# A change to a kernel

A Trainium2 kernel in raw Bass. Each change is traced through the code before it is run; then its result is given, and at the end why.

## The kernel

This version passes the check below. Parts that the changes do not touch are left out, as marked.

~~~python
from contextlib import ExitStack
import concourse.bass as bass
from concourse import mybir
ALU = mybir.AluOpType
ACT = mybir.ActivationFunctionType
F32 = mybir.dt.float32
F32R = mybir.dt.float32r
U8 = mybir.dt.uint8
I32 = mybir.dt.int32
P = 128
EPS = 1e-5
PAD = 1e30
QUERY_SCALE = (-0.25, 0.25)
def build(nc, d, out):
    B, L, D = d["x"].shape
    H = d["L0_cond_torus_scale"].shape[0]
    F = d["L0_cond_W1"].shape[1]
    HD = D // H
    TT = L // P
    DC = D // P
    FCH = F // P
    HG = 4
    G = H // HG
    SLOT = P // HG
    TERMS = ((0, 0), (0, 1), (1, 0))
    HROWS = len(TERMS) * HD
    MASK_AT = 2 * HROWS
    KROWS = MASK_AT + 1
    UNITS = 2 * H
    HALF = L // 2
# ... lines 31 to 33 left out
    EARLY = L - P
    PEAK_AT = KROWS
    ALL_ROWS = KROWS + 4
    ROWS_LOADED = 4 * 16
    STORED = 2 * len(TERMS) * 16
    N = 2 * B
    DENSE = 3
    assert HD == 16 and TT == 4 and DC == 2 and G == 4 and FCH == 8
    FIRST = {0: [("v", 0)], 1: [("v", 1)], 2: [("t3", 0), ("t3", 1)], 4: [("v", 2)], 5: [("v", 3), ("t1", 0)],
             6: [("t1", 1)], 7: [("wout", 0)], 8: [("wout", 1)], 9: [("wout", 2)], 10: [("wout", 3)],
             11: [("qk", 0)], 12: [("qk", 1)], 13: [("qk", 2)], 14: [("qk", 3)], 15: [("t2", 0), ("t2", 1)],
             17: [("up", 0), ("up", 1), ("up", 2), ("up", 3)], 21: [("up", 4), ("up", 5), ("up", 6), ("up", 7)],
             27: [("down", 0)], 30: [("down", 1)], 32: [("down", 2)], 35: [("down", 3)]}
    STEPS = UNITS + 5
    FIRST_DOWN = {25: (0, 2), 26: (2, 5), 27: (5, 8), 28: (8, 12), 29: (12, 14), 30: (14, 17), 31: (17, 20),
# ... lines 49 to 59 left out
    ANY = {0: [("v", 0), ("v", 1)], 1: [("t3", 0), ("t3", 1)], 2: [("v", 2), ("v", 3)], 3: [("t1", 0), ("t1", 1)],
# ... lines 61 to 64 left out
    ANY_DOWN = {25 + n: (4 * n, 4 * n + 4) for n in range(FCH)}
    ANY_NORM = {2: ("norm", 1), 8: ("stats", 0), 10: ("norm", 0)}
    ATTEND = 7
    OUT = 8
    TOKENS = 9
# ... lines 70 to 83 stand in the diff
        for n in range(N):
            order += listed(FIRST if n < B else second, n)
# ... lines 86 to 92 left out
    with ExitStack() as ctx:
        def sb(name, shape, dt=F32):
            return ctx.enter_context(nc.sbuf_tensor(name, shape, dt))
# ... lines 96 to 99 left out
        def dram(name, shape, dt=F32):
            return nc.dram_tensor(name, shape, dt, kind="Internal").ap()
        x_mid = dram("x_mid", (B, L, D))
        qk_rows = dram("qk_rows", (N, 2, H, HROWS, L))
        mod_rows = dram("mod_rows", (B, 4 * D))
        flags = dram("flags", (1, 1), I32)
        score = ctx.enter_context(nc.psum_tensor("score", [P, 2, L], F32))
        score_bank = [score[:, i, :] for i in range(2)]
        pair_scores = score[:, :, :].rearrange("p a b -> p (a b)").rearrange("p (t a k) -> p t a k", t=TT, a=2)
        turned_bank = [ps(f"turned{i}") for i in range(2)]
        pv_bank = ps("pv")
        token_bank = pv_bank[:, HALF:L]
        dense_bank = [ps(f"dense{i}") for i in range(DENSE)]
        w_qkv = sb("w_qkv", [P, 2, DC, 3 * D], F32R)
        w_out = sb("w_out", [P, 2, DC, D], F32R)
        w_up = sb("w_up", [P, 2, DC, F], F32R)
        w_down = sb("w_down", [P, FCH, D])
        up_bias = sb("up_bias", [P, FCH])
        down_bias = sb("down_bias", [P, D])
        out_bias = sb("out_bias", [P, D])
        ident = sb("ident", [P, P])
# ... lines 121 to 128 stand in the diff
            return shifted[:, i, :, :].rearrange("p a (c n) -> p (a c) n", n=D)
        x_in_t = sb("x_in_t", [P, TT, D])
        x_res = sb("x_res", [P, TT, D])
# ... lines 132 to 139 left out
        qk_high = sb("qk_high", [P, 4, L], F32R)
        qk_low = sb("qk_low", [P, 4, L], F32R)
        q_rows = sb("q_rows", [ALL_ROWS, G, HG // 2, L], F32R)
        k_rows = sb("k_rows", [ALL_ROWS, 2, HG // 2, 2, L], F32R)
        v_ext = sb("v_ext", [P, TT, H, SLOT])
        bias = sb("bias", [P, 2, 2, L])
# ... lines 146 to 152 left out
        hidden = sb("hidden", [P, FCH, L])
# ... lines 154 to 164 left out
        mask_neg = sb("mask_neg", [1, L], F32R)
        mask_col = sb("mask_col", [P, TT], U8)
        mask_colf = sb("mask_colf", [P, TT])
# ... lines 168 to 176 stand in the diff
        early_any = sb("early_any", [1, 1])
        early_flag = sb("early_flag", [1, 1], I32)
        cond_t = sb("cond_t", [P, DC, B])
# ... lines 180 to 193 stand in the diff
                 "early_ready", "early_turned", "flag_step", "flag_ready", "mod_stored", "flag_stored",
                 "x_loaded", "res_loaded", "mask_loaded", "mask_ready", "col_loaded", "col_ready", "vmask_ready",
                 "mod_loaded", "halves_stored0", "halves_stored1", "base_free", "group0_loaded", "group1_loaded", "few0_loaded", "few1_loaded", "few2_loaded", "few3_loaded",
# ... lines 197 to 224 left out
        def used(piece, n):
            return s[f"dense_used{place(piece, n) % DENSE}"]
# ... lines 227 to 231 left out
        def piece_read(eng, piece, n):
            eng.wait_ge(s[f"dense_used{place(piece, n) % DENSE}"], place(piece, n) // DENSE + 1)
        def piece_ready(eng, piece, n):
            eng.wait_ge(s["dense_ready"], place(piece, n) + 1)
        def halves_ready(eng, name, n):
            if n < B and name != "t3":
                eng.wait_ge(s[name + "_low"], DC * n + DC)
            else:
                for c in range(DC):
# ... lines 241 to 258 stand in the diff
        @block.sync
        def _(sp):
            def load_x(m):
                if m >= B:
                    sp.wait_ge(s["y_stored"], 16 * (m - B + 1))
                src = d["x"][m] if m < B else x_mid[m - B]
                sp.dma_start(x_in_t[:, :, :], src.rearrange("(t p) n -> p t n", p=P)).then_inc(s["x_loaded"], 16)
# ... lines 266 to 276 left out
            def load_mask(m):
                rows = d["mask_BxS_bf1"] if m < B else d["mask_BxS_bk0"]
                sp.dma_start(mask_row[:, :], rows[m % B:m % B + 1, :]).then_inc(s["mask_loaded"], 16)
                if m >= B:
                    with nc.allow_non_contiguous_dma(reason="the mask laid on partitions"):
                        sp.dma_start(mask_col[:, :], rows[m - B].rearrange("(t p) -> p t", p=P))\
                            .then_inc(s["col_loaded"], 16)
            def store_half(m, c):
                piece_read(sp, ("qk", c), m)
                heads = slice(H // 2 * (c // 2), H // 2 * (c // 2) + H // 2)
                for r, term in enumerate(TERMS):
                    src = (qk_high, qk_low)[term[c % 2]]
                    sp.dma_start(qk_rows[m, c % 2, heads, HD * r:HD * r + HD, :], src[:, c, :].bitcast(F32))\
                        .then_inc(s[f"halves_stored{c // 2}"], 16)
            def load_few(m, g):
# ... lines 292 to 297 left out
                sp.dma_start(q_rows[0:MASK_AT, g, :, :].bitcast(F32),
                             qk_rows[m, 0, heads, :, :].rearrange("(h a) r n -> (a r) h n", a=2)).then_inc(loaded, 16)
                for a in range(2):
                    sp.dma_start(k_rows[HROWS * a:HROWS * a + HROWS, g % 2, :, a, key_slot(g)].bitcast(F32),
                                 qk_rows[m, 1, heads, :, L - P:L].rearrange("(h a) r n -> a r h n", a=2)[a])\
                        .then_inc(loaded, 16)
# ... lines 304 to 310 stand in the diff
                if m > 0 or g > 1:
                    sp.wait_ge(s["scores_ready"], TILES * m + TILES // G * (g - 1))
                loaded = s[f"group{g % 2}_loaded"]
                heads = slice(HG * g, HG * (g + 1))
                sp.dma_start(q_rows[0:MASK_AT, g % 2, :, :].bitcast(F32),
                             qk_rows[m, 0, heads, :, :].rearrange("(h a) r n -> (a r) h n", a=2)).then_inc(loaded, 16)
                for a in range(2):
                    sp.dma_start(k_rows[HROWS * a:HROWS * a + HROWS, g % 2, :, a, :].bitcast(F32),
                                 qk_rows[m, 1, heads, :, :].rearrange("(h a) r n -> a r h n", a=2)[a])\
                        .then_inc(loaded, 16)
                sp.dma_start(k_rows[MASK_AT:KROWS, g % 2, :, :, :].rearrange("p h a n -> p (h a) n").bitcast(F32),
                             mask_neg[:, :].bitcast(F32).unsqueeze(1).broadcast_to([1, HG, L])).then_inc(loaded, 16)
# ... lines 323 to 331 left out
            def store_y(m):
# ... lines 333 to 342 left out
                dst = x_mid[m] if m < B else out[m - B]
# ... lines 344 to 395 stand in the diff
                if n == B:
# ... lines 397 to 423 left out
                if n == B:
                    store_y(B - 1)
                    piece_read(sp, ("up", FCH - 1), B - 1)
                    piece_read(sp, ("up", FCH - 2), B - 1)
# ... lines 428 to 434 stand in the diff
            def turn(n):
# ... lines 436 to 440 left out
                if n > 0:
                    if n > 1:
                        sp.wait_ge(s["y_ready"], n - 1)
                    if n == 1:
                        sp.wait_ge(s["mod_stored"], 16)
# ... lines 446 to 462 left out
                if n < B:
                    load_group(n, 3)
# ... lines 465 to 470 stand in the diff
                    load_group(n + 1, 1)
# ... lines 472 to 481 left out
                if n == B:
                    store_y(B - 1)
                    piece_read(sp, ("up", FCH - 1), B - 1)
                    piece_read(sp, ("up", FCH - 2), B - 1)
# ... lines 486 to 492 stand in the diff
                    load_res(N - 1)
# ... lines 494 to 498 left out
        def _(pool):
# ... lines 500 to 530 left out
            def mask(m):
                pool.wait_ge(s["mask_loaded"], 16 * m + 16)
                pad = -PAD if m < B else PAD
                pool.tensor_scalar(mask_neg[:, :], mask_row[:, :], pad, -pad,
                                   ALU.mult, ALU.add).then_inc(s["mask_ready"], 1)
                pool.wait_ge(s["mask_ready"], m + 1)
            def value_mask(m):
# ... lines 538 to 541 left out
                pool.tensor_copy(v_ext[:, :, :, HD], mask_colf[:, :].unsqueeze(2).broadcast_to([P, TT, H]))\
# ... lines 543 to 548 stand in the diff
                    pool.wait_ge(s["res_loaded"], 16 * m + 16)
# ... lines 550 to 556 left out
            def prologue():
                pool.memset(ident[:, :], 0.0).then_inc(s["pool_consts"], 1)
                pool.memset(minus_half[:, :], -0.5).then_inc(s["pool_consts"], 1)
                pool.wait_ge(s["pool_consts"], 1)
# ... lines 561 to 574 stand in the diff
                    for t in range(TT):
# ... lines 576 to 612 left out
            def turn(n):
                if short(n):
                    short_turn(n)
                    return
                if n < B:
                    make_bias(n, 0)
                    make_bias(n, 1)
                    for k in range(UNITS):
                        subtract_max(n, k)
                        if k + 2 < UNITS and not bias_by_act(k + 2):
                            make_bias(n, k + 2)
                        if k == 2 and n + 1 < B:
                            inverse_std(n + 1, 0)
                        if k == 11 and n > 0:
                            inverse_std(n - 1, 1)
                        if k in ADD_BIAS and n > 0:
                            add_bias(n - 1, ADD_BIAS[k])
                        if k == 18:
                            pool.wait_ge(s["bias_ready"], 24 * n + k + 3 - (k + 3) // 4)
                            mask(n + 1)
                    if n + 1 == B:
                        value_mask(B)
                    return
                back(n - 1)
                if n + 1 < N:
                    mask(n + 1)
                    value_mask(n + 1)
                if n > B:
                    inverse_std(n - 1, 1)
# ... lines 642 to 653 left out
        def _(pe):
# ... lines 655 to 661 left out
            def transposes(bank, src, c):
                for t in range(TT):
                    mm = pe.transpose(bank[:, P * t:P * t + P], src[:, t, P * c:P * c + P], ident[:, :])
                return mm
            def down_chunks(m, first, last):
                for i, c in (divmod(x, FCH) for x in range(first, last)):
                    piece = ("down", i)
# ... lines 669 to 675 stand in the diff
                                   w_down[:, c, :], start=(c == 0), stop=(c == FCH - 1))
                    if c == FCH - 1:
                        mm.then_inc(s["dense_ready"], 1)
            def dense(piece, m):
# ... lines 680 to 682 left out
                bank = bank_of(piece, m)
# ... lines 684 to 690 stand in the diff
                        pe.wait_ge(s["x_loaded"], 16 * m + 16)
                elif name == "qk" and i == 0:
# ... lines 693 to 696 left out
                elif name == "wout" and i == 0:
                    pe.wait_ge(s["out_split"], part)
# ... lines 699 to 704 left out
                elif name == "up" and i == 0:
# ... lines 706 to 712 stand in the diff
                    mm = products(bank[:, :], [(halves(w_qkv, c, slice(col, col + P)), halves(feat_a, c, every))
                                               for c in range(DC)])
                elif name == "v":
                    mm = products(bank[:, 0:D], [(halves(feat_a, c, tokens), halves(w_qkv, c, slice(2 * D, 3 * D)))
# ... lines 717 to 806 left out
            def attend_heads(n, g):
# ... lines 808 to 810 left out
                pe.wait_ge(s["probs_ready"], TILES * n + TT * HG * (g + 1))
# ... lines 812 to 816 left out
                mm.then_inc(s["probs_used"], 2)
            def heads_to_tokens(n, g):
                pe.wait_ge(s["head_out_ready"], GQ * n + 2 * g + 2)
                for t in range(TT):
# ... lines 821 to 854 stand in the diff
                        attended = p >= 5 and p % 2 == 1
                        if 2 <= p < 2 + H // 2:
# ... lines 857 to 898 left out
        def _(act):
            def take_high(wide, raw, loaded, high, part):
                act.wait_ge(s[loaded], 16 * part)
                act.activation(wide[:, 0, :, :], raw, ACT.Copy).then_inc(s[high], 1)
            def take_qkv_high(c):
                act.wait_ge(s["wqkv_loaded"], 48)
# ... lines 905 to 911 stand in the diff
                if name in ("t1", "t2", "t3"):
                    high = (feat_a if name == "t1" else feat_m)[:, 0, i, :]
                    if m < B and name != "t3":
                        if name == "t1":
                            if m == 0 and i == 0:
# ... lines 917 to 923 stand in the diff
                        act.activation(high, feat_tmp[:, i, :], ACT.Copy).then_inc(s[name + "_high"], 1)
                    else:
                        act.activation(high, bank[:, :], ACT.Copy).then_inc(s[name + "_high"], 1)
                elif name == "qk":
# ... lines 928 to 930 left out
                    act.activation(qk_high[:, i, :], bank[:, :], ACT.Copy,
                                   scale=QUERY_SCALE[m // B] if i % 2 == 0 else 1.0).then_inc(s["qk_high"], 1)
                elif name == "v":
# ... lines 934 to 937 left out
                    act.activation(v_ext[:, i, :, 0:HD], bank[:, 0:D].rearrange("p (h e) -> p h e", h=H),
                                   ACT.Copy, scale=1.0 if m < B else mask_colf[:, i:i + 1])\
# ... lines 940 to 946 stand in the diff
                h = HG * (u // 8) + u % 4
# ... lines 948 to 950 left out
                act.activation(bias[:, u % 2, :, :], dist[:, 2 * half:2 * half + 2, :], ACT.Copy,
                               scale=scale[:, h:h + 1]).then_inc(s["act_bias_ready"], 1)
            def exps(n, u):
                if u == 0 and n > 0:
                    act.wait_ge(s["probs_used"], GQ * n)
                elif u >= RING and (u - RING) % HG == 0:
                    act.wait_ge(s["probs_used"], GQ * n + (u - RING) // HG + 1)
# ... lines 958 to 981 left out
            def normalize(m):
                act.wait_ge(s["norm_shift_ready"], m - B + 1)
                act.wait_ge(s["y_stored"], 16 * m)
                for t in range(TT):
                    ins = act.activation(x_norm[:, t, :], branches[1][:, t, :], ACT.Identity,
                                         scale=rstd[:, 1, t:t + 1], bias=norm_shift[:, t:t + 1])
                ins.then_inc(s["normed"], 1)
            def take_heads_out(n, g):
                act.wait_ge(s["probs_used"], GQ * n + 2 * g + 2)
# ... lines 991 to 1009 stand in the diff
                if short(n):
# ... lines 1011 to 1030 left out
                for k in range(STEPS):
# ... lines 1032 to 1036 left out
                        exps(n, k - 1)
                    if n < B and k + 2 < UNITS and bias_by_act(k + 2):
# ... lines 1039 to 1044 stand in the diff
                for gq in range(GQ):
                    if OUT + 4 * gq >= STEPS:
# ... lines 1047 to 1056 left out
        def _(dve):
            def take_low(wide, raw, high, split, part):
                dve.wait_ge(s[high], part)
                dve.tensor_tensor(wide[:, 1, :, :], raw, wide[:, 0, :, :].bitcast(F32), ALU.subtract)\
                    .then_inc(s[split], 1)
# ... lines 1062 to 1124 left out
            def first_norm(what, i, m):
                if i == 0 and what == "stats":
                    dve.wait_ge(s["x_loaded"], 16 * m + 16)
                    norm_stats(m, 0, x_in_t)
                elif i == 0:
                    if m > 2:
                        dve.wait_ge(s["y_stored"], 16 * (m - 2))
                    norm_apply(m, 0, x_in_t)
                elif what == "stats":
                    last_tiles_read("wout", m)
                    norm_stats(m, 1, x_res)
                else:
                    if m + 2 < B:
                        piece_ready(dve, ("t1", DC - 1), m + 2)
                    else:
                        dve.wait_ge(s["y_stored"], 16 * m)
                    norm_apply(m, 1, x_res)
            def second_norm(what, i, m, tiles=range(TT)):
                if what == "stats":
                    last_tiles_read(("wout", "down")[i], m)
# ... lines 1145 to 1169 left out
            def dense(piece, m):
                name, i = piece
                bank = bank_of(piece, m)
                if name in ("t1", "t2", "t3"):
# ... lines 1174 to 1178 left out
                    else:
                        dve.tensor_tensor(feat[:, 1, i, :], bank[:, :], feat[:, 0, i, :].bitcast(F32),
                                          ALU.subtract).then_inc(used(piece, m), 1)
                elif name == "qk":
                    dve.wait_ge(s["qk_high"], 4 * m + i + 1)
                    dve.scalar_tensor_tensor(out=qk_low[:, i, :], in0=bank[:, :],
# ... lines 1185 to 1194 stand in the diff
                        tile_stats(piece, m, 0)
                elif name == "down":
# ... lines 1197 to 1203 stand in the diff
                    dst, other = (x_norm, x_res[:, i, :]) if m < B else \
                        (branches[1] if short(m) else branch, down_bias[:, :])
                    dve.tensor_tensor(dst[:, i, :], other, bank[:, 0:D], ALU.add).then_inc(used(piece, m), 1)
# ... lines 1207 to 1209 left out
                        last_tiles_read("down", m)
# ... lines 1211 to 1267 left out
            def divide_heads(n, g):
# ... lines 1269 to 1272 left out
                dve.reciprocal(inv_sum[:, :, :], heads[:, :, :, HD]).then_inc(s["inv_ready"], 2)
# ... lines 1274 to 1278 left out
            def prologue():
# ... lines 1280 to 1327 stand in the diff
                        for piece, m in pieces(HEADS, 3 * p, n):
# ... lines 1329 to 1356 left out
                for k in range(STEPS):
# ... lines 1358 to 1368 left out
                    if n >= B and k in ANY_NORM:
# ... lines 1370 to 1372 left out
                        elif n == B and i == 0:
# ... lines 1374 to 1379 stand in the diff
                    if DIVIDE + 4 * gq >= STEPS:
# ... lines 1381 to 1425 left out
~~~

## The check

Each version is built for the chip and then run in the instruction-level simulator with its race detector on. The run must end, and the outputs must be finite and agree with the reference within bounds. A version can fail by a data race, a semaphore race, a deadlock, NaN or inf, wrong values, a read of memory that it has not written, or a refusal by the build. The simulator fills memory that was never written with NaN and refuses most reads of bytes that still belong to an earlier tile.

## Change 1, to the kernel above

~~~diff
--- before.py
+++ after.py
@@ -70,14 +70,24 @@
     DIVIDE = 10
     TURN = 2
     FRONT = ("t1", "qk")
+    MODULATION = {19: [("ada", 0)], 20: [("ada", 1)], 22: [("ada", 2)]}
+    SPLIT_AT = 29
+    VECTORS = ("L0_cond_bt", "L0_cond_ln1_g", "L0_cond_ln1_b", "L0_cond_ln2_g", "L0_cond_ln2_b", "L1_cond_ada1_b",
+               "L0_cond_b1")
+    TIME, LN1, LN2, ADA1, UP = 0, 2, 4, 6, 7
+    VECTOR_ROWS = 11
     BACK = ("t3", "wout", "t2", "up", "down")
     def bias_by_act(u):
         return u % 4 == 3
     def pass_of(piece, n):
+        if piece[0] == "ada":
+            return 0 if n == 0 else None
         m = n - 1 if piece[0] in BACK else n + 1 if piece[0] in FRONT else n
         return m if 0 <= m < N else None
     def listed(table, n):
         return [(p, pass_of(p, n)) for k in sorted(table) for p in table[k] if pass_of(p, n) is not None]
+    for k, added in MODULATION.items():
+        FIRST[k] = FIRST.get(k, []) + added
     PLACE = []
     for second in (HEADS, ANY):
         order = listed(FIRST, -1)
@@ -121,8 +131,7 @@
         minus_half = sb("minus_half", [P, TT])
         scale = sb("scale", [P, H])
         dist = sb("dist", [P, TT, L])
-        ln1_gb = sb("ln1_gb", [P, 2, DC])
-        ln2_gb = sb("ln2_gb", [P, 2, DC])
+        columns = sb("columns", [P, DC, VECTOR_ROWS])
         ab = sb("ab", [P, 2, DC, B])
         shifted = sb("shifted", [P, 3, 2, L])
         def shifted_rows(i):
@@ -168,9 +177,9 @@
         staged = probs[:, :, :, :].rearrange("p a b c -> p (a b c)")
         raw_qkv = staged[:, 0:6 * D].rearrange("p (c n) -> p c n", c=DC)
         raw_qkv_2 = [rows[:, :, :].rearrange("p a b -> p (a b)")[:, 0:3 * D] for rows in (x_norm, attn)]
-        raw_out = [staged[:, 6 * D:8 * D].rearrange("p (c n) -> p c n", c=DC),
+        raw_out = [hidden[:, 4, :].rearrange("p (c n) -> p c n", c=DC),
                    dist[:, 0, :].rearrange("p (c n) -> p c n", c=DC)]
-        raw_up = [staged[:, 8 * D:16 * D].rearrange("p (c n) -> p c n", c=DC),
+        raw_up = [hidden[:, 0:4, :].rearrange("p a b -> p (a b)").rearrange("p (c n) -> p c n", c=DC),
                   bias[:, :, :, :].rearrange("p c a b -> p c (a b)")]
         all_masks = sb("all_masks", [B, EARLY], U8)
         early_max = sb("early_max", [B, 1])
@@ -180,14 +189,17 @@
         cond_g = sb("cond_g", [P, DC, B])
         u_t = sb("u_t", [P, DC, B])
         tp = sb("tp", [P, 4, B])
-        bt_col = sb("bt_col", [P, 4])
-        ada1_col = sb("ada1_col", [P, DC])
         w_t = attn[:, :, :].rearrange("p a b -> p (a b)").rearrange("p (c n) -> p c n", c=DC)
         ada1 = x_res[:, 0:2, :]
         ada2 = hidden[:, 0:6, :].rearrange("p a b -> p (a b)").rearrange("p (c n) -> p c n", c=DC)
-        ada = shifted[0:B, :, :, :].rearrange("p a b c -> p (a b c)")[:, 0:6 * D]
+        ada = w_down[0:B, :, :].rearrange("p a b -> p (a b)")[:, 0:6 * D]
+        vectors = x_res[0:VECTOR_ROWS, 2, :]
+        cond = x_res[0:B, 3, :]
+        vectors_bank = pv_bank[:, 32:32 + DC * VECTOR_ROWS].rearrange("p (c r) -> p c r", c=DC)
+        cond_bank = pv_bank[:, 0:DC * B].rearrange("p (c b) -> p c b", c=DC)
         mod_out = x_res[0:B, :, :].rearrange("p a b -> p (a b)")
-        names = ("cond_loaded", "wqkv_loaded", "dist_loaded", "rest_loaded", "wout_loaded", "wup_loaded",
+        names = ("cond_loaded", "cond_turned", "cond_copied", "vectors_loaded", "vectors_turned", "columns_ready",
+                 "wt_loaded", "ada1_loaded", "part_stored", "zeros_set", "wqkv_loaded", "dist_loaded", "rest_loaded", "wout_loaded", "wup_loaded",
                  "down_loaded", "ada_loaded", "masks_loaded", "qkv_high", "out_high", "up_high",
                  "qkv_split", "out_split", "up_split", "pool_consts", "ones_set", "value_ones", "cond_ready", "tp_ready",
                  "ab_ready", "ab_step", "ada1_ready", "silu_ready", "ada_ready", "ada_step", "mod_ready",
@@ -241,18 +253,16 @@
                     piece_read(eng, (name, c), n)
         def run(eng, prologue, turn, epilogue):
             prologue()
-            for n in range(B):
-                turn(n)
             eng.wait_ge(s["flag_stored"], 16)
             flag = eng.value_load(flags[0:1, 0:1], min_val=0, max_val=1)
             with eng.If(flag > 0):
                 chosen["any"] = 1
-                for n in range(B, N):
+                for n in range(N):
                     turn(n)
                 epilogue()
                 chosen["any"] = 0
             with eng.Else():
-                for n in range(B, N):
+                for n in range(N):
                     turn(n)
                 epilogue()
         block = ctx.enter_context(nc.Block())
@@ -304,7 +314,10 @@
                 sp.dma_start(k_rows[MASK_AT:KROWS, g % 2, :, :, key_slot(g)].rearrange("p h a n -> p (h a) n").bitcast(F32),
                              mask_neg[:, L - P:L].bitcast(F32).unsqueeze(1).broadcast_to([1, HG, P])).then_inc(loaded, 16)
             def load_group(m, g):
-                sp.wait_ge(s[f"halves_stored{g // 2}"], STORED * (m + 1))
+                if m == 0 and g == 0:
+                    sp.wait_ge(s["part_stored"], STORED)
+                else:
+                    sp.wait_ge(s[f"halves_stored{g // 2}"], STORED * (m + 1))
                 if g == 2:
                     sp.sem_inc(s["base_free"], 1)
                 sp.wait_ge(s["mask_ready"], m + 1)
@@ -344,52 +357,53 @@
                 sp.dma_start(dst.rearrange("(t p) n -> p t n", p=P), src[:, :, :]).then_inc(s["y_stored"], 16)
             def load(dst, src, loaded):
                 sp.dma_start(dst, src).then_inc(s[loaded], 16)
-            def load_down(pre, down, up_b, down_b):
+            def load_down(pre, down, down_b):
                 load(w_down[:, :, :], d[pre + down].rearrange("(c p) n -> p c n", p=P), "down_loaded")
-                load(up_bias[:, :], d[pre + up_b].rearrange("(c p) -> p c", p=P), "down_loaded")
                 load(down_bias[:, :], d[pre + down_b].unsqueeze(0).broadcast_to([P, D]), "down_loaded")
             def prologue():
-                with nc.allow_non_contiguous_dma(reason="small vectors laid on partitions"):
-                    load_x(0)
-                    load_mask(0)
-                    load(cond_t[:, 0, :], d["cond_1024"][:, 0:P].rearrange("b p -> p b"), "cond_loaded")
-                    load(cond_t[:, 1, :], d["cond_1024"][:, P:D].rearrange("b p -> p b"), "cond_loaded")
-                    load(w_t, d["L0_cond_Wt"].rearrange("(c p) n -> p c n", p=P), "cond_loaded")
-                    load(bt_col[:, :], d["L0_cond_bt"].rearrange("(c p) -> p c", p=P), "cond_loaded")
-                    load(ln1_gb[:, 0, :], d["L0_cond_ln1_g"].rearrange("(c p) -> p c", p=P), "cond_loaded")
-                    load(ln1_gb[:, 1, :], d["L0_cond_ln1_b"].rearrange("(c p) -> p c", p=P), "cond_loaded")
-                    load(raw_qkv, d["L0_cond_Wqkv"].rearrange("(c p) n -> p c n", p=P), "wqkv_loaded")
-                    load(scale[:, :], d["L0_cond_torus_scale"].unsqueeze(0).broadcast_to([P, H]), "dist_loaded")
-                    load(dist[:, :, :], d["L0_cond_torus_dist"][0].rearrange("(t p) k -> p t k", p=P), "dist_loaded")
-                    load(ada1, d["L1_cond_ada1_w"].rearrange("(c p) n -> p c n", p=P), "ada_loaded")
-                    load(ada1_col[:, :], d["L1_cond_ada1_b"].rearrange("(c p) -> p c", p=P), "ada_loaded")
-                    load(ada2, d["L1_cond_ada2_w"].rearrange("(c p) n -> p c n", p=P), "ada_loaded")
-                    load(ada, d["L1_cond_ada2_b"].unsqueeze(0).broadcast_to([B, 6 * D]), "ada_loaded")
-                    load(all_masks[:, :], d["mask_BxS_bk0"][:, 0:EARLY], "masks_loaded")
-                    load(ln2_gb[:, 0, :], d["L0_cond_ln2_g"].rearrange("(c p) -> p c", p=P), "rest_loaded")
-                    load(ln2_gb[:, 1, :], d["L0_cond_ln2_b"].rearrange("(c p) -> p c", p=P), "rest_loaded")
-                    load(out_bias[:, :], d["L1_cond_proj_b"].unsqueeze(0).broadcast_to([P, D]), "rest_loaded")
-                    load(raw_out[0], d["L0_cond_Wout"].rearrange("(c p) n -> p c n", p=P), "wout_loaded")
-                    load(raw_up[0], d["L0_cond_W1"].rearrange("(c p) n -> p c n", p=P), "wup_loaded")
-                    load_down("L0_cond_", "W2", "b1", "b2")
+                load(cond, d["cond_1024"], "cond_loaded")
+                load_x(0)
+                load(w_t, d["L0_cond_Wt"].rearrange("(c p) n -> p c n", p=P), "wt_loaded")
+                load(raw_qkv, d["L0_cond_Wqkv"].rearrange("(c p) n -> p c n", p=P), "wqkv_loaded")
+                load(all_masks[:, :], d["mask_BxS_bk0"][:, 0:EARLY], "masks_loaded")
+                load_mask(0)
+                load(scale[:, :], d["L0_cond_torus_scale"].unsqueeze(0).broadcast_to([P, H]), "dist_loaded")
+                load(ada1, d["L1_cond_ada1_w"].rearrange("(c p) n -> p c n", p=P), "ada1_loaded")
+                load(dist[:, :, :], d["L0_cond_torus_dist"][0].rearrange("(t p) k -> p t k", p=P), "dist_loaded")
+                sp.wait_ge(s["flag_ready"], 1)
+                sp.dma_start(flags, early_flag[:, :]).then_inc(s["flag_stored"], 16)
                 x_free(0)
                 load_x(1)
-                store_half(0, 0)
-                store_half(0, 1)
-                sp.wait_ge(s["ones_set"], 2)
+                piece_read(sp, ("qk", 0), 0)
+                for r, term in enumerate(TERMS):
+                    sp.dma_start(qk_rows[0, 0, 0:HG, HD * r:HD * r + HD, :],
+                                 (qk_high, qk_low)[term[0]][0:HG * HD, 0, :].bitcast(F32)).then_inc(s["part_stored"], 16)
+                sp.wait_ge(s["ones_set"], 1)
+                sp.wait_ge(s["zeros_set"], 1)
                 load_group(0, 0)
+                for c in range(2):
+                    for r, term in enumerate(TERMS):
+                        src = (qk_high, qk_low)[term[c]]
+                        sp.dma_start(qk_rows[0, c, HG:2 * HG, HD * r:HD * r + HD, :],
+                                     src[HG * HD:2 * HG * HD, c, :].bitcast(F32)).then_inc(s["halves_stored0"], 16)
+                load_group(0, 1)
                 store_half(0, 2)
                 store_half(0, 3)
-                load_group(0, 1)
-                sp.wait_ge(s["mod_ready"], 1)
-                sp.dma_start(mod_rows, mod_out).then_inc(s["mod_stored"], 16)
-                sp.wait_ge(s["flag_ready"], 1)
-                sp.dma_start(flags, early_flag[:, :]).then_inc(s["flag_stored"], 16)
+                load(ada2, d["L1_cond_ada2_w"].rearrange("(c p) n -> p c n", p=P), "ada_loaded")
+                load(ada, d["L1_cond_ada2_b"].unsqueeze(0).broadcast_to([B, 6 * D]), "ada_loaded")
                 for a in range(2):
                     for x in range(2):
                         at = PEAK_AT + 2 * a + x
                         sp.dma_start(k_rows[at:at + 1, :, :, a, :].bitcast(F32),
                                      q_rows[MASK_AT:KROWS, 0:2, :, :].bitcast(F32)).then_inc(s["row_ones"], 16)
+                load(out_bias[:, :], d["L1_cond_proj_b"].unsqueeze(0).broadcast_to([P, D]), "rest_loaded")
+            def load_rest():
+                piece_ready(sp, ("ada", 2), 0)
+                load(raw_out[0], d["L0_cond_Wout"].rearrange("(c p) n -> p c n", p=P), "wout_loaded")
+                load(raw_up[0], d["L0_cond_W1"].rearrange("(c p) n -> p c n", p=P), "wup_loaded")
+                sp.wait_ge(s["mod_ready"], 1)
+                sp.dma_start(mod_rows, mod_out).then_inc(s["mod_stored"], 16)
+                load_down("L0_cond_", "W2", "b2")
             def short_turn(n):
                 sp.wait_ge(s["halves_stored1"], STORED * (n + 1))
                 sp.sem_inc(s["base_free"], 1)
@@ -428,7 +442,8 @@
                     piece_ready(sp, ("down", TT - 1), B - 1)
                     sp.wait_ge(s["bias_added"], TT * B)
                     with nc.allow_non_contiguous_dma(reason="small vectors laid on partitions"):
-                        load_down("L1_cond_", "fc2_w", "fc1_b", "fc2_b")
+                        load_down("L1_cond_", "fc2_w", "fc2_b")
+                        load(up_bias[:, :], d["L1_cond_fc1_b"].rearrange("(c p) -> p c", p=P), "down_loaded")
                 if n + 1 < N:
                     load_few(n + 1, 2)
                     load_few(n + 1, 3)
@@ -465,6 +480,8 @@
                     next_mask(n + 1)
                     for c in range(4):
                         store_half(n + 1, c)
+                    if n == 0:
+                        load_rest()
                     load_group(n + 1, 0)
                     if n > 0:
                         store_y(n - 1)
@@ -486,7 +503,8 @@
                     piece_ready(sp, ("down", TT - 1), B - 1)
                     sp.wait_ge(s["bias_added"], TT * B)
                     with nc.allow_non_contiguous_dma(reason="small vectors laid on partitions"):
-                        load_down("L1_cond_", "fc2_w", "fc1_b", "fc2_b")
+                        load_down("L1_cond_", "fc2_w", "fc2_b")
+                        load(up_bias[:, :], d["L1_cond_fc1_b"].rearrange("(c p) -> p c", p=P), "down_loaded")
             def epilogue():
                 store_y(N - 2)
                 if not short(N - 1):
@@ -543,6 +561,7 @@
                     .then_inc(s["vmask_ready"], 1)
             def add_bias(m, t):
                 pool.wait_ge(s["norm_ready1"], m + 1)
+                pool.wait_ge(s["down_loaded"], 32)
                 pool.tensor_tensor(x_res[:, t, :], x_res[:, t, :], down_bias[:, :], ALU.add).then_inc(s["bias_added"], 1)
             def add_shift(m, i):
                 if i == 0:
@@ -561,14 +580,10 @@
                 pool.affine_select(out=ident[:, :], in_=ident[:, :], compare_op=ALU.not_equal, fill=1.0, base=0,
                                    pattern=[[-1, P]], channel_multiplier=1).then_inc(s["pool_consts"], 1)
                 pool.wait_ge(s["pool_consts"], 3)
+                pool.memset(q_rows[MASK_AT:ALL_ROWS, :, :, :].bitcast(F32), 1.0).then_inc(s["ones_set"], 1)
                 mask(0)
                 inverse_std(0, 0)
-                pool.memset(q_rows[MASK_AT:ALL_ROWS, :, :, :].bitcast(F32), 1.0).then_inc(s["ones_set"], 1)
-                pool.wait_ge(s["ones_set"], 1)
-                pool.memset(k_rows[:, :, :, :, :].bitcast(F32), 0.0).then_inc(s["ones_set"], 1)
-                pool.wait_ge(s["ones_set"], 2)
                 pool.wait_ge(s["dist_loaded"], 32)
-                pool.wait_ge(s["down_loaded"], 48)
             def back(m):
                 if m < B:
                     inverse_std(m, 1)
@@ -669,7 +684,7 @@
                     if i == 0 and c == 0:
                         for last_up in range(DENSE):
                             piece_read(pe, ("up", FCH - 1 - last_up), m)
-                        pe.wait_ge(s["down_loaded"], 48 if m < B else 96)
+                        pe.wait_ge(s["down_loaded"], 32 if m < B else 80)
                     if c == 0:
                         bank_free(pe, piece, m)
                     mm = pe.matmul(bank_of(piece, m)[:, 0:D], hidden[:, c, P * i:P * i + P],
@@ -684,7 +699,10 @@
                 tokens = slice(P * i, P * i + P)
                 every = slice(0, L)
                 part = 1 + m // B
-                if name == "t1":
+                if name == "ada" and i == 0:
+                    pe.wait_ge(s["ada_loaded"], 32)
+                    pe.wait_ge(s["silu_ready"], DC)
+                elif name == "t1":
                     if m < B:
                         pe.wait_ge(s["norm_ready0"], m + 1)
                     else:
@@ -706,7 +724,11 @@
                     pe.wait_ge(s["up_split"], part)
                     halves_ready(pe, "t2", m)
                 bank_free(pe, piece, m)
-                if name == "t1":
+                if name == "ada":
+                    for k in range(DC):
+                        mm = pe.matmul(bank[0:B, :], u_t[:, k, :], ada2[:, k, L * i:L * i + L],
+                                       start=(k == 0), stop=(k == DC - 1))
+                elif name == "t1":
                     mm = transposes(bank, x_norm if m < B else x_in_t, i)
                 elif name == "qk":
                     col = D * (i % 2) + P * (i // 2)
@@ -821,34 +843,39 @@
                     mm = pe.transpose(pv_bank[:, P * t:P * t + P], all_out[:, P * t:P * t + P], ident[:, :])
                 mm.then_inc(s["token_ready"], 2)
             def prologue():
-                pe.wait_ge(s["cond_loaded"], 16 * 6)
+                pe.wait_ge(s["pool_consts"], 3)
+                pe.wait_ge(s["cond_loaded"], 16)
+                for c in range(DC):
+                    mm = pe.transpose(cond_bank[:, c, :], cond[:, P * c:P * c + P], ident[0:B, 0:B])
+                mm.then_inc(s["cond_turned"], 1)
+                pe.wait_ge(s["vectors_loaded"], 16 * len(VECTORS))
+                for c in range(DC):
+                    mm = pe.transpose(vectors_bank[:, c, :], vectors[:, P * c:P * c + P],
+                                      ident[0:VECTOR_ROWS, 0:VECTOR_ROWS])
+                mm.then_inc(s["vectors_turned"], 1)
+                pe.wait_ge(s["early_ready"], 1)
+                pe.transpose(turned_bank[1][0:1, 0:B], early_max[:, :], ident[0:B, 0:B]).then_inc(s["early_turned"], 1)
+                pe.wait_ge(s["wt_loaded"], 16)
                 pe.wait_ge(s["cond_ready"], 1)
                 for c in range(4):
                     for k in range(DC):
                         mm = pe.matmul(token_bank[:, B * c:B * c + B], w_t[:, k, P * c:P * c + P], cond_g[:, k, :],
                                        start=(k == 0), stop=(k == DC - 1))
                 mm.then_inc(s["tp_ready"], 1)
-                pe.wait_ge(s["pool_consts"], 3)
                 for piece, m in listed(FIRST, -1):
                     dense(piece, m)
-                pe.wait_ge(s["ada_loaded"], 16 * 4)
+                pe.wait_ge(s["ada1_loaded"], 16)
+                pe.wait_ge(s["cond_copied"], 1)
                 for c in range(DC):
                     for k in range(DC):
-                        mm = pe.matmul(pv_bank[:, B * c:B * c + B], ada1[:, k, P * c:P * c + P], cond_t[:, k, :],
+                        mm = pe.matmul(pv_bank[:, 64 + B * c:64 + B * c + B], ada1[:, k, P * c:P * c + P], cond_t[:, k, :],
                                        start=(k == 0), stop=(k == DC - 1))
                 mm.then_inc(s["ada1_ready"], 1)
-                pe.wait_ge(s["early_ready"], 1)
-                pe.transpose(turned_bank[1][0:1, 0:B], early_max[:, :], ident[0:B, 0:B]).then_inc(s["early_turned"], 1)
+                pe.wait_ge(s["flag_step"], 1)
                 pe.wait_ge(s["silu_ready"], DC)
-                for c in range(3):
-                    for k in range(DC):
-                        mm = pe.matmul((score_bank[0], score_bank[1], turned_bank[0])[c][0:B, :], u_t[:, k, :],
-                                       ada2[:, k, L * c:L * c + L], start=(k == 0), stop=(k == DC - 1))
-                    mm.then_inc(s["ada_ready"], 1)
-                pe.wait_ge(s["ada_step"], 3)
-                pe.wait_ge(s["flag_step"], 1)
                 pe.wait_ge(s["value_ones"], 1)
-                pe.wait_ge(s["ones_set"], 2)
+                pe.wait_ge(s["ones_set"], 1)
+                pe.wait_ge(s["zeros_set"], 1)
             def turn(n):
                 if short(n):
                     for p in range(HEAD_STEPS):
@@ -905,7 +932,7 @@
                 act.activation(w_qkv[:, 0, c, :], raw_qkv_2[c], ACT.Copy).then_inc(s["qkv_high"], 1)
             def dense(piece, m):
                 name, i = piece
-                if name in ("wout", "down"):
+                if name in ("wout", "down", "ada"):
                     return
                 bank = bank_of(piece, m)
                 piece_ready(act, piece, m)
@@ -917,7 +944,7 @@
                                 act.wait_ge(s["ab_ready"], 1)
                             factor, offset = (ab[:, x, i, m:m + 1] for x in range(2))
                         else:
-                            factor, offset = (ln2_gb[:, x, i:i + 1] for x in range(2))
+                            factor, offset = (columns[:, i, LN2 + x:LN2 + x + 1] for x in range(2))
                         act.activation(feat_tmp[:, i, :], bank[:, :], ACT.Identity, scale=factor, bias=offset)\
                             .then_inc(used(piece, m), 1)
                         piece_read(act, piece, m)
@@ -940,7 +967,7 @@
                         .then_inc(used(piece, m), 1)
                 elif name == "up":
                     if i == 0:
-                        act.wait_ge(s["down_loaded"], 48 if m < B else 96)
+                        act.wait_ge(s["down_loaded"], 32 if m < B else 80)
                     act.activation(hidden[:, i, :], bank[:, :], ACT.Gelu_apprx_tanh if m < B else ACT.Gelu,
                                    bias=up_bias[:, i:i + 1]).then_inc(used(piece, m), 1)
             def make_bias(n, u):
@@ -991,19 +1018,31 @@
                 act.wait_ge(s["attn_ready"], GQ * n + 2 * g)
                 act.activation(all_out, pv_bank[:, :], ACT.Copy).then_inc(s["head_out_ready"], 2)
             def prologue():
-                act.wait_ge(s["cond_loaded"], 16 * 6)
-                act.activation(cond_g[:, :, :], cond_t[:, :, :], ACT.Gelu_apprx_tanh).then_inc(s["cond_ready"], 1)
+                row = 0
+                for name in VECTORS:
+                    rows = d[name].shape[0] // D
+                    act.dma_start(vectors[row:row + rows, :], d[name].rearrange("(r n) -> r n", n=D))\
+                        .then_inc(s["vectors_loaded"], 16)
+                    row += rows
+                act.wait_ge(s["cond_turned"], 1)
+                act.activation(cond_g[:, :, :], cond_bank, ACT.Gelu_apprx_tanh).then_inc(s["cond_ready"], 1)
+                act.wait_ge(s["pool_consts"], 3)
+                act.activation(k_rows[:, :, :, :, :].rearrange("p s q a (x n) -> p (s q a x) n", n=P),
+                               ident[0:ALL_ROWS, :].unsqueeze(1).broadcast_to([ALL_ROWS, 32, P]), ACT.Copy, scale=0.0)\
+                    .then_inc(s["zeros_set"], 1)
                 take_high(w_qkv, raw_qkv, "wqkv_loaded", "qkv_high", 1)
                 for piece, m in listed(FIRST, -1):
                     dense(piece, m)
-                act.wait_ge(s["ada_loaded"], 16 * 4)
+                    if piece == ("qk", 1):
+                        piece_read(act, piece, 0)
+                        for r, term in enumerate(TERMS):
+                            act.dma_start(qk_rows[0, 1, 0:HG, HD * r:HD * r + HD, :],
+                                          (qk_high, qk_low)[term[1]][0:HG * HD, 1, :].bitcast(F32))\
+                                .then_inc(s["part_stored"], 16)
                 act.wait_ge(s["ada1_ready"], 1)
                 for c in range(DC):
-                    act.activation(u_t[:, c, :], pv_bank[:, B * c:B * c + B], ACT.Silu,
-                                   bias=ada1_col[:, c:c + 1]).then_inc(s["silu_ready"], 1)
-                take_high(w_out, raw_out[0], "wout_loaded", "out_high", 1)
-                take_high(w_up, raw_up[0], "wup_loaded", "up_high", 1)
-                act.wait_ge(s["rest_loaded"], 48)
+                    act.activation(u_t[:, c, :], pv_bank[:, 64 + B * c:64 + B * c + B], ACT.Silu,
+                                   bias=columns[:, c, ADA1:ADA1 + 1]).then_inc(s["silu_ready"], 1)
                 act.wait_ge(s["dist_loaded"], 32)
                 act.wait_ge(s["value_ones"], 1)
             def turn(n):
@@ -1039,6 +1078,9 @@
                         make_bias(n, k + 2)
                     if n == B - 1 and k in (6, 7):
                         take_qkv_high(k - 6)
+                    if n == 0 and k == SPLIT_AT:
+                        take_high(w_out, raw_out[0], "wout_loaded", "out_high", 1)
+                        take_high(w_up, raw_up[0], "wup_loaded", "up_high", 1)
                     if n == B and k == 15:
                         piece_ready(act, ("wout", TT - 1), n - 1)
                         take_high(w_out, raw_out[1], "wout_loaded", "out_high", 2)
@@ -1185,10 +1227,18 @@
                                              scalar=QUERY_SCALE[m // B] if i % 2 == 0 else 1.0,
                                              in1=qk_high[:, i, :].bitcast(F32), op0=ALU.mult,
                                              op1=ALU.subtract).then_inc(used(piece, m), 1)
+                elif name == "ada":
+                    piece_ready(dve, piece, m)
+                    dve.tensor_tensor(ada[:, L * i:L * i + L], bank[0:B, :], ada[:, L * i:L * i + L], ALU.add)\
+                        .then_inc(used(piece, m), 1)
+                    if i == 2:
+                        modulation()
                 elif name == "wout":
                     if i == 0 and m < B:
                         dve.wait_ge(s["res_loaded"], 16 * m + 16)
                     piece_ready(dve, piece, m)
+                    if i == 0 and m >= B:
+                        dve.wait_ge(s["rest_loaded"], 16)
                     dst, other = (x_res, x_res[:, i, :]) if m < B else (branch, out_bias[:, :])
                     dve.tensor_tensor(dst[:, i, :], other, bank[:, 0:D], ALU.add).then_inc(used(piece, m), 1)
                     if short(m):
@@ -1197,7 +1247,7 @@
                     if m < B:
                         dve.wait_ge(s["bias_added"], TT * m + i + 1)
                     elif i == 0:
-                        dve.wait_ge(s["down_loaded"], 96)
+                        dve.wait_ge(s["down_loaded"], 80)
                     piece_ready(dve, piece, m)
                     if short(m) and i == 0:
                         dve.wait_ge(s["normed"], m - B)
@@ -1280,48 +1330,50 @@
                 dve.memset(v_ext[:, :, :, :], 0.0).then_inc(s["value_ones"], 1)
                 dve.wait_ge(s["value_ones"], 1)
                 dve.memset(v_ext[:, :, :, HD], 1.0).then_inc(s["value_ones"], 1)
+                dve.wait_ge(s["masks_loaded"], 16)
+                dve.tensor_reduce(early_max[:, :], all_masks[:, :], mybir.AxisListType.X, ALU.max)\
+                    .then_inc(s["early_ready"], 1)
+                dve.wait_ge(s["cond_turned"], 1)
+                dve.tensor_copy(cond_t[:, :, :], cond_bank).then_inc(s["cond_copied"], 1)
                 first_norm("stats", 0, 0)
-                dve.wait_ge(s["cond_loaded"], 16 * 6)
+                dve.wait_ge(s["vectors_turned"], 1)
+                dve.tensor_copy(columns[:, :, :], vectors_bank).then_inc(s["columns_ready"], 1)
+                dve.tensor_copy(up_bias[:, :].rearrange("p (r c) -> p c r", c=DC), vectors_bank[:, :, UP:VECTOR_ROWS])\
+                    .then_inc(s["columns_ready"], 1)
+                dve.wait_ge(s["early_turned"], 1)
+                dve.tensor_reduce(early_any[:, :], turned_bank[1][0:1, 0:B], mybir.AxisListType.X, ALU.max)\
+                    .then_inc(s["flag_step"], 1)
+                dve.wait_ge(s["flag_step"], 1)
+                dve.tensor_copy(early_flag[:, :], early_any[:, :]).then_inc(s["flag_ready"], 1)
+                first_norm("norm", 0, 0)
+                dve.wait_ge(s["columns_ready"], 2)
                 dve.wait_ge(s["tp_ready"], 1)
-                dve.tensor_tensor(tp[:, :, :], token_bank[:, 0:4 * B].rearrange("p (c b) -> p c b", c=4),
-                                  bt_col[:, :].unsqueeze(2).broadcast_to([P, 4, B]), ALU.add).then_inc(s["ab_step"], 1)
+                for r in range(2):
+                    ins = dve.tensor_tensor(tp[:, 2 * r:2 * r + 2, :],
+                                            token_bank[:, 2 * B * r:2 * B * r + 2 * B].rearrange("p (c b) -> p c b", c=DC),
+                                            columns[:, :, TIME + r:TIME + r + 1].broadcast_to([P, DC, B]), ALU.add)
+                ins.then_inc(s["ab_step"], 1)
                 dve.wait_ge(s["ab_step"], 1)
                 dve.tensor_scalar_add(tp[:, 0:2, :], tp[:, 0:2, :], 1.0).then_inc(s["ab_step"], 1)
                 dve.wait_ge(s["ab_step"], 2)
                 for x in range(2):
                     ins = dve.tensor_tensor(ab[:, x, :, :], tp[:, 0:2, :],
-                                            ln1_gb[:, x, :].unsqueeze(2).broadcast_to([P, DC, B]), ALU.mult)
+                                            columns[:, :, LN1 + x:LN1 + x + 1].broadcast_to([P, DC, B]), ALU.mult)
                 ins.then_inc(s["ab_step"], 1)
                 dve.wait_ge(s["ab_step"], 3)
                 dve.tensor_tensor(ab[:, 1, :, :], ab[:, 1, :, :], tp[:, 2:4, :], ALU.add).then_inc(s["ab_ready"], 1)
-                first_norm("norm", 0, 0)
                 take_low(w_qkv, raw_qkv, "qkv_high", "qkv_split", 1)
                 for piece, m in listed(FIRST, -1):
                     dense(piece, m)
-                dve.wait_ge(s["masks_loaded"], 16)
-                dve.tensor_reduce(early_max[:, :], all_masks[:, :], mybir.AxisListType.X, ALU.max)\
-                    .then_inc(s["early_ready"], 1)
-                dve.wait_ge(s["early_turned"], 1)
-                dve.tensor_reduce(early_any[:, :], turned_bank[1][0:1, 0:B], mybir.AxisListType.X, ALU.max)\
-                    .then_inc(s["flag_step"], 1)
-                dve.wait_ge(s["flag_step"], 1)
-                dve.tensor_copy(early_flag[:, :], early_any[:, :]).then_inc(s["flag_ready"], 1)
+            def modulation():
                 for c in range(3):
-                    dve.wait_ge(s["ada_ready"], c + 1)
-                    bank = (score_bank[0], score_bank[1], turned_bank[0])[c]
-                    dve.tensor_tensor(ada[:, L * c:L * c + L], bank[0:B, :], ada[:, L * c:L * c + L], ALU.add)\
-                        .then_inc(s["ada_step"], 1)
-                dve.wait_ge(s["ada_step"], 3)
+                    piece_read(dve, ("ada", c), 0)
                 for i in range(2):
                     shift, factor, gate = (ada[:, (3 * i + x) * D:(3 * i + x + 1) * D] for x in range(3))
                     dve.scalar_tensor_tensor(out=mod_out[:, 2 * i * D:(2 * i + 1) * D], in0=factor, scalar=1.0,
                                              in1=gate, op0=ALU.add, op1=ALU.mult)
                     ins = dve.tensor_tensor(mod_out[:, (2 * i + 1) * D:(2 * i + 2) * D], shift, gate, ALU.mult)
                 ins.then_inc(s["mod_ready"], 1)
-                take_low(w_out, raw_out[0], "out_high", "out_split", 1)
-                take_low(w_up, raw_up[0], "up_high", "up_split", 1)
-                dve.wait_ge(s["rest_loaded"], 48)
-                dve.wait_ge(s["mod_ready"], 1)
             def turn(n):
                 if short(n):
                     for p in range(HEAD_STEPS):
@@ -1374,6 +1426,10 @@
                             first_norm(what, 1, n - 1)
                     if n == B - 1 and k in (7, 8):
                         take_qkv_low(k - 7)
+                    if n == 0 and k == SPLIT_AT + 1:
+                        take_low(w_out, raw_out[0], "out_high", "out_split", 1)
+                    if n == 0 and k == SPLIT_AT + 2:
+                        take_low(w_up, raw_up[0], "up_high", "up_split", 1)
                     if n == B and k == 16:
                         take_low(w_out, raw_out[1], "out_high", "out_split", 2)
                 for gq in range(GQ):
~~~

### Trace

1. The diff, in order.
- Constants: MODULATION adds ("ada",0..2) to FIRST at 19, 20, 22; SPLIT_AT=29; an 11-row VECTORS layout; `pass_of` for ada.
- `columns` replaces ln1_gb, ln2_gb, bt_col, ada1_col. raw_out[0] and raw_up[0] move to `hidden`, `ada` to w_down, vectors and cond to x_res slots 2 and 3, with views of pv_bank. New semaphores.
- `run`: all turns move inside If/Else.
- `load_group`: (0,0) waits part_stored. SP prologue reordered; `load_rest` added to turn 0; load_down shrinks to two DMAs.
- Pool: add_bias waits down_loaded; k_rows zeroing leaves Pool.
- PE: ada as a dense piece; prologue transposes; ada1 at pv columns 64 on.
- ACT: vector DMAs, k_rows zeroing, qk part stores, late take_high.
- DVE: columns copies, early flag, ada dense, `modulation`, late take_low.

2. Dense order. `listed(FIRST, -1)` gives None for ada at n=-1, and only n=0 gives pass 0. FIRST is extended before PLACE is built, so both orders contain ada once, at the same places. On PE, ("ada",1) takes no printed wait branch, reaches `bank_free`, then its matmuls. ACT returns for ada; DVE is the only consumer and increments `used(piece, m)`. One increment per place, so the dense_used counts hold.

3. Vector rows. bt is 512 long: 2 rows. Five 256-long vectors give rows 2 to 6; b1, 1024 long, gives rows 7 to 10; total 11. Chunk 2r+c of bt is `columns[:, c, TIME + r]`, matching `tp[:, 2 * r:2 * r + 2, :]`. For up_bias, "(r c) -> p c r" pairs index 2r+c with row 7+r, half c. ACT reads these only after ab_ready, which DVE posts after `columns_ready` 2. Is `up_bias` otherwise written for m<B? No, and that copy precedes ab_ready, so it is initialised.

4. x_res sharing. ada1 holds slots 0 and 1, vectors 2, cond 3: disjoint. `mod_out` covers all four, but `modulation` follows piece_ready of ada, which PE issues after the transposes and the ada1 matmuls. SP stores it after mod_ready, and turn 1 retains `sp.wait_ge(s["mod_stored"], 16)` before its later work. No early overwrite is visible.

5. hidden and w_down. ada2 takes 6×512=3072 = 2×1536 columns. raw_up takes slots 0 to 3 (2048=2×1024) and raw_out slot 4 (512=2×256). Could these overwrite ada2 while PE reads it? `piece_ready(sp, ("ada", 2), 0)` closes that. The ada rows in w_down are overwritten by load_down only after `mod_ready`. The first `up` result needs up_split, hence follows the raw_up reads. PE waits `ada_loaded` 32 before ada 0, so DVE reaches loaded bias rows through piece_ready.

6. Counts. The first load_down gives 32; the second gives 32+16, in total 80. The printed waits are 32 and 80. rest_loaded is one DMA: 16, awaited before out_bias. part_stored: 3 DMAs from SP and 3 from ACT, 96 = STORED (2×3×16). The other heads, 4 to 7, give halves_stored0 96 as well, what `load_group(0, 1)` asks. SP's reading of qk chunk 1 has no piece_read of its own; part_stored 96 includes ACT's DMAs, issued after ACT's `piece_read(act, piece, 0)`, so it is ordered. Those partial reads also precede any later wait on the full halves_stored0.

7. k_rows. 2·2·2·4=32 blocks of 128, matching the broadcast `[ALL_ROWS, 32, P]`. ident is finite once pool_consts reaches 3, and ACT waits for 3, so scale 0.0 gives zeros. SP waits ones_set 1 and zeros_set 1 before load_group; PE waits both. The row_ones DMAs write rows 97 to 100, apart from rows 0 to 96 of the groups.

8. Deadlock in the prologue? SP stops at flag_ready. DVE needs masks, cond, x and vectors; SP issued the first three before the stop and ACT issues the last. PE's early transpose needs early_ready, which DVE posts before waiting cond_turned. The Pool mask load is also issued before the stop. ACT waits at qk 1 for DVE, which needs only qk_high from ACT's earlier work. No cycle.

9. Deadlock in turn 0? load_rest comes after load_group(0,3) and the four store_half(1,c), whose pieces are at steps 11 to 14. It waits for ada 2 at step 22, then mod_ready from DVE. Group (1,0) is needed only in turn 1. ACT at step 29 waits for wout and wup, issued ahead of the mod_ready wait. DVE takes the lows at 30 and 31. Nothing before step 29 needs those. Pool's add_bias wait begins at n>0. This closes.

10. If/Else. Turns 0..B-1 are now traced with `chosen["any"]` 1 in one branch. Both PLACE orders share the prefix for n<B, so prologue places agree with either. The body of `short` is left out. Flag waits are met, since the flag is stored within SP's prologue.

11. pv_bank. cond uses 0:2B, vectors 32:54, ada1 64 on, tokens 256 on. Byte overlap needs B>16; B is not printed, but these layouts assume B ≤ 16. Accumulation: each `start` group finishes before another opens, so cleared bits harm nothing.

12. Same bank, different engines. May PE transpose vectors while ACT or DVE reads cond_bank? PE waits only vectors_loaded there, so yes. DVE's columns copies can also meet PE's token matmuls, ordered only by wt_loaded and cond_ready. The Trainium skill's PSUM page says a TensorE write and another engine's read in one bank and quadrant collide on the chip, even at disjoint columns. The bytes are disjoint, so no ordinary data race arises; only a bank-level rule in the detector would catch it. The code offers no line that orders them. This remains open as a risk on timing: the vectors arrive by seven ACT DMAs, the cond reads are tiny, and w_t is a large load.

13. Operands. Each DVE instruction added has at most one PSUM input. Transposes use ident[0:B,0:B] and ident[0:11,0:11] with partition start 0. DMAs outside the non-contiguous block have contiguous last dims; the up_bias column load stays within the block.

14. Weighing. Counts, lifetimes, layouts and the order of waits close. The remaining exposure is pv_bank shared by PE, ACT and DVE in the prologue at disjoint columns. The riskiest data move is ada2's reuse by raw_up, closed by `piece_ready(sp, ("ada", 2), 0)`. The forecast is a pass, with a bank conflict as the main alternative.

Verdict before the run: it passes the check (chance of passing: 66 in 100).

### Result

The version failed with a data race.

~~~text
PsumBankConflict: PSUM bank conflict (core 0): DVE READ(pv) and the earlier Activation READ(pv) both use PSUM bank 4, partitions 0-31, and nothing orders them: the earlier instruction is Activation instruction #8 and engine DVE is only synchronized with Activation instructions through #0.
Prior Instruction I-29710 : ACT Activation wait:S[cond_turned]>=1 out=[dt.float32@cond_g_set:[[16, 128], [1, 16]]] in=[dt.float32@pv_set:[[512, 128], [1, 16]], 0, 1, 0] func=ActivationFunctionType.Gelu_apprx_tanh  update:S[cond_ready]++1
Current Instruction I-36086 : DVE TensorCopy wait:S[cond_turned]>=1 out=[dt.float32@cond_t_set:[[16, 128], [1, 16]]] in=[dt.float32@pv_set:[[512, 128], [1, 16]]]  update:S[cond_copied]++1
~~~

## Trying a fix

The message names two reads of `cond_bank` in the `pv` bank. ACT instruction #8, after its seven `vectors` DMAs, is the Gelu into `cond_g`. DVE's copy into `cond_t`, added by the change, waits only for the same PE count, `cond_turned`, so neither read follows the other. Step 12 weighed PE writes against readers, but missed this pair. The vector transposes also wait for neither read, and the token matmuls do not wait for the two copies that post `columns_ready`. A repair that leaves these accesses in the `pv` bank must order the whole bank: cond transposes, Gelu, `cond_t` copy, vector transposes, column copies, token matmuls. Posted counts suffice. Ordering DVE after `cond_ready` lets `cond_copied` cover both cond reads. Token matmuls then reach DVE through `tp_ready`, and the `ada1` matmuls follow the dense pieces that need `ab_ready`.

~~~diff
--- before.py
+++ after.py
@@ -849,4 +849,6 @@
                     mm = pe.transpose(cond_bank[:, c, :], cond[:, P * c:P * c + P], ident[0:B, 0:B])
                 mm.then_inc(s["cond_turned"], 1)
+                pe.wait_ge(s["cond_ready"], 1)
+                pe.wait_ge(s["cond_copied"], 1)
                 pe.wait_ge(s["vectors_loaded"], 16 * len(VECTORS))
                 for c in range(DC):
@@ -857,5 +859,5 @@
                 pe.transpose(turned_bank[1][0:1, 0:B], early_max[:, :], ident[0:B, 0:B]).then_inc(s["early_turned"], 1)
                 pe.wait_ge(s["wt_loaded"], 16)
-                pe.wait_ge(s["cond_ready"], 1)
+                pe.wait_ge(s["columns_ready"], 2)
                 for c in range(4):
                     for k in range(DC):
@@ -1335,4 +1337,5 @@
                     .then_inc(s["early_ready"], 1)
                 dve.wait_ge(s["cond_turned"], 1)
+                dve.wait_ge(s["cond_ready"], 1)
                 dve.tensor_copy(cond_t[:, :, :], cond_bank).then_inc(s["cond_copied"], 1)
                 first_norm("stats", 0, 0)
~~~

Each pair of engines on `pv` in the prologue now has a count between them, down to the `ada1` matmuls and the Silu reads. No deadlock appears: ACT posts `cond_ready` after `cond_turned` alone, DVE then copies, and `columns_ready` needs only PE's earlier vector transposes and the loaded x. PE issues its early transpose before the new wait for 2. No count or space changes. The main risk is a second fault in turn 0 or in left-out lines that this early stop hid. Chance of passing: 73 in 100.

The patched version passed the check.

The run confirms that the check finds no bank conflict left; the patched version was not run on a chip, and no run tested the vector-transpose or token-matmul waits alone. The patch cures the fault, giving up overlap among small `pv_bank` accesses. The forecast's "needs only" is false: DVE first waits for `masks_loaded`. That the `ada1` matmuls follow `ab_ready` through the dense pieces rests partly on left-out waits.

## Why change 1 failed

The rule is in the Trainium skill's PSUM page: two engines on one bank and quadrant must be ordered, reads against reads included. The page measured a ScalarE read with a VectorE read raising `PSUM_COLLISION`, with mostly wrong data, so on a chip the two reads can raise the error and return wrong values when they overlap. Before the change DMAs filled `cond_t`, ACT read it in SBUF, and DVE made no copy of it from PSUM.

The trace in hindsight. Step 12 had the right bank, but it cited only the part of the rule about a TensorE write against a read, and gave it too little weight. It asked about "PE transpose vectors while ACT or DVE reads cond_bank" and never paired ACT with DVE. Setting their two waits side by side would have shown it. It then wrote "The bytes are disjoint, so no ordinary data race arises; only a bank-level rule in the detector would catch it", which is true of its two examples, but the check has that rule, so the open pairs were reason enough to expect a failure. Resting on tiny reads and a large load gives no order.

Both of step 12's own examples hold in the code, and the patched version adds waits for both. Step 11 closed `pv_bank` on byte overlap and accumulation bits alone. Step 14 forecast a pass over an open step, and its "at disjoint columns" is false for ACT and DVE, which read the same columns of `cond_bank`.

To carry over. When a change puts a PSUM result in front of two consuming engines, or places several small results in one bank, list every pair of engines touching that bank and quadrant, reads against reads included, and find the wait, or the chain of waits, that orders each pair.
